# A change to a kernel

A Trainium2 kernel in raw Bass. Each change is traced through the code before it is run; then its result is given, and at the end why.

## The inputs

From the reference program:

~~~python
kernel_name = 'mk_gps_d1_gnn_r32_a1e355'
~~~

The reference program's inputs, by name, type and shape:

~~~text
x: float32 [3125, 256]
src: int32 [50000]
dst: int32 [50000]
edge_weight: float32 [50000]
L0_gnn_W: float32 [512, 256]
L0_gnn_b: float32 [256]
L0_mix_w_qkv: float32 [768, 256, 5]
L0_mix_bn_gamma: float32 [768]
L0_mix_bn_beta: float32 [768]
L0_mix_w_dw: float32 [768, 1, 5]
L0_mix_w_pw: float32 [768, 32, 1]
L0_mix_w_res: float32 [256, 512, 1]
L0_mix_b_res: float32 [256]
L0_ffn_Wr: float32 [256, 8]
L0_ffn_br: float32 [8]
L0_ffn_ln_g: float32 [8, 256]
L0_ffn_ln_b: float32 [8, 256]
L0_ffn_W1: float32 [8, 256, 1024]
L0_ffn_b1: float32 [8, 1024]
L0_ffn_W2: float32 [8, 1024, 256]
L0_ffn_b2: float32 [8, 256]
~~~

## The kernel

This version passes the check below. Parts that the changes do not touch are left out, as marked.

~~~python
from contextlib import ExitStack
import numpy as np
import concourse.bass as bass
from concourse import mybir
ALU = mybir.AluOpType
ACT = mybir.ActivationFunctionType
AX = mybir.AxisListType.X
F32 = mybir.dt.float32
# ... lines 9 to 14 stand in the diff
NT = N // T
EC = E // T
KC = 20
# ... lines 18 to 24 stand in the diff
EB = (EC * T + NT * 127) // 128
BQ = 104
assert EB <= 4 * BQ
SPARE = 4 * BQ * EG
MID = float(KG * GE // 2)
Q3 = 768
OC = Q3 // 128
NG = 16
TC = 500
NE, H = 8, 1024
TB = (2 * N + NE * 127) // 128
ZG = NE + 2
ZW = C + ZG
LA = [0, 3, 6, 9, 12, 13]
LN_ = 3
WIDE = 12
# ... lines 41 to 45 left out
AHEAD = 10
# ... lines 47 to 57 left out
MAXNORM = float(np.float32(1.0 - 1e-5))
REACH = float(np.arctanh(np.float64(MAXNORM)))
MIN_NORM = 1e-15
ATT_EPS = 1e-15
GR = 15
def need(eng, sem, count):
    if isinstance(count, int) and count <= 0:
        return
    eng.wait_ge(sem, count)
def over(eng, count, ring, body, ahead=0, peel=1):
    last = (count - ahead) // ring
    for t in range(min(peel * ring, count)):
        body(t, t % ring, t // ring)
    if last > peel:
        with eng.Fori(peel, last) as i:
            for s in range(ring):
# ... lines 74 to 79 stand in the diff
    with ExitStack() as ctx:
        def sb(name, shape, dt=F32):
            return ctx.enter_context(nc.sbuf_tensor(name, shape, dt))
        def sem(name):
            return ctx.enter_context(nc.semaphore(name))
        A = sb("arena_a", [128, OC * N])
        CC = sb("arena_c", [128, NT * C + 2 * N + GR * C])
        D = sb("arena_d", [128, 4 * H])
        ED = sb("arena_e", [128, 4 * H])
        X = sb("x", [128, NT, C])
        node = sb("node", [128, 4 * C])
        junk = [node[0:T, C * s:C * s + C] for s in range(2)]
        squares = node[0:T, 0:Q3]
        gnn2 = node[:, :].rearrange("p (k c) -> p k c", k=2)
        small = sb("small", [128, 1680])
        bn = sb("bn", [128, 50 * OC])
        def cutter(area):
            at = [0]
            def cut(n, dt=F32):
                a = area[:, at[0]:at[0] + n]
                at[0] += n
                return a if dt == F32 else a.bitcast(dt)
            return cut
        HC = A[:, :].rearrange("p (j n) -> p j n", j=OC)
# ... lines 104 to 106 left out
        S = CC[:, 0:2 * N]
        HT = S.rearrange("p (k n) -> p k n", k=2)
# ... lines 109 to 111 left out
        cut = cutter(small)
        iota, ident, tri, ones = [cut(128) for _ in range(4)]
# ... lines 114 to 129 left out
        prod = A[0:T, 0:NT * EC // 2].bitcast(F16).rearrange("p (t c k) -> p t c k", t=NT, c=KC)
        cut = cutter(A[:, NT * EC // 2:])
        same = cut((KC - 1) * EC // 2, BF16)[0:T, :].rearrange("p (s n) -> p s n", s=KC - 1)
        tile_c = cut(EC // 2, BF16)[0:T, :]
        pc = cut(EC)[0:T, :]
        e_q = cut(EC // 2, BF16)[0:T, :]
        member = A[0:T, NT * EC:NT * EC + NT * EC // 2].bitcast(BF16).rearrange("p (t c k) -> p t c k", t=NT, c=KC)
        cut = cutter(A)
        hotq = [cut(NQ * KC // 2, BF16)[0:T, :].rearrange("p (a q c) -> p a q c", q=NQ, c=2) for _ in range(2)]
        hotf = [cut(NF * NQ * KC // 2, BF16)[0:T, :].rearrange("p (a n c) -> p a n c", n=NF * NQ, c=2) for _ in range(2)]
        cut = cutter(A[:, 15000:])
        src_i, dst_i = [cut(EC, I32)[0:T, :] for _ in range(2)]
        w_e, src_f, tile_f, e1 = [cut(EC)[0:T, :] for _ in range(4)]
        zero = S[:, 3750:3750 + SPARE // BQ * GE * NF // 2]
        cut = cutter(A[:, 15000:])
# ... lines 145 to 147 left out
        cut = cutter(ED)
        field = cut(NF * EC // 2, BF16)[0:T, :].rearrange("p (f c) -> p f c", f=NF)
        iota_c = cut(128 * 4 // 2, BF16)[0:T, :].rearrange("p (n c) -> p n c", c=4)
        staged = cut(NK * GE * NF // 2)
        ebase = staged[0:T, 0:NT * NK // 2].bitcast(F16)
        stage = staged.bitcast(BF16).rearrange("p (k n) -> p k n", k=NK)
        didx = cut(NK, I32)
        keep_on = cut((NK - 1) * NT // 2 + 1, BF16)[:, 0:(NK - 1) * NT].rearrange("p (k t) -> p k t", t=NT)
        carry = [cut(GE * NF // 2, BF16)[0:NT, :] for _ in range(2)]
        gfirst_t = cut(NK)[0:NT, :]
        tile_row = ED[:, 4096 - BQ:4096].bitcast(I32)
        place_hot = A[0:NT, 10000:10000 + NK * 64].bitcast(BF16).rearrange("p (k n) -> p k n", k=NK)
        cut = cutter(ED)
        recs_raw = cut(4 * 128 * NF // 2, BF16)[0:BQ, :].rearrange("p (q e f) -> p q e f", q=4, f=NF)
        wcols = cut(4 * BQ)
        gix = cut(4 * BQ, I32)
        rowb = cut(2 * BQ, BF16)
        cut = cutter(ED)
# ... lines 166 to 174 stand in the diff
        epack = cut(1)[0:BQ, :]
        etile_i = cut(1, I32)[0:BQ, :]
        in_tile, in_chunk = [cut(NT * NK) for _ in range(2)]
        assert 2 * EC + 3 * NK * NT + 4 * NT + 6 <= 2700
        cut = cutter(R[:, GR * C - 256:])
        ident_b, tri_b, ones_b = [cut(64, BF16) for _ in range(3)]
        ident_h = cut(64, F16)
        cut = cutter(R)
        pa, pb = [cut(EC)[0:T, :] for _ in range(2)]
        e_p = bn[0:T, 40:40 + EC // 2].bitcast(BF16)
        cut = cutter(D)
        ng, gcum, gcum2, gfirst, koff, delta = [cut(NT * NK) for _ in range(6)]
        tot_b = cut(NT * NK // 2, BF16)[0:T, :]
        dest, over_, spare, keep = [cut(NK) for _ in range(4)]
        dumped = cut(NK)
        gtile, nblk, bcum = [cut(NT) for _ in range(3)]
        cut = cutter(D)
# ... lines 192 to 196 left out
        cut = cutter(D)
        oT = [cut(500).rearrange("p (k n) -> p k n", k=4) for _ in range(2)]
        osq = cut(512)[0:T, :]
        cut = cutter(bn)
# ... lines 201 to 203 left out
        cut = cutter(S)
# ... lines 205 to 209 left out
        b2f = ED[0:NE, 3660:3660 + C]
        cut = cutter(D)
        bhi, bmid, blo = [cut(C // 2, BF16)[0:NE, :] for _ in range(3)]
        zT = [cut(2 * T).rearrange("p (k n) -> p k n", k=2) for _ in range(2)]
        cut = cutter(D)
# ... lines 215 to 220 left out
        cut = cutter(D)
        gel = [cut(H) for _ in range(2)]
        W1b = [a.rearrange("p (k h) -> p k h", k=2) for a in (D[:, 2 * H:4 * H], ED[:, 0:2 * H])]
        xsb = [ED[:, 2880 + ZW * s:2880 + ZW * s + ZW] for s in range(4)]
        cut = cutter(A[:, NE * (2 * H + C // 2):])
        xeT = [cut(2 * 128).rearrange("p (k n) -> p k n", k=2) for _ in range(2)]
        ysb = [cut(C) for _ in range(2)]
        cut = cutter(ED)
# ... lines 229 to 240 left out
        cut = cutter(bn)
        fetch, home = [cut(TB, I32) for _ in range(2)]
# ... lines 243 to 247 left out
        expert_row = CC[:, NE * 8 * C:NE * 8 * C + TB].bitcast(I32)
        ps = ctx.enter_context(nc.psum_tensor("ps", [128, 8, 512], F32))
        psf = ps[:, :, :].rearrange("p b n -> p (b n)")
        def pair(b):
            return ps[0:T, 6 + b // 2 % 2, C * (b % 2):C * (b % 2) + C]
        ld_src, ld_edges, ld_w, ld_bd = sem("ld_src"), sem("ld_edges"), sem("ld_w"), sem("ld_bd")
        ld_x = [sem(f"ld_x{u}") for u in range(5)]
        ld_g = sem("ld_g")
        zeroed, bd_zeroed = sem("zeroed"), sem("bd_zeroed")
        filled = sem("filled")
        pool_c = sem("pool_c")
        dve_step, pool_step = sem("dve_step"), sem("pool_step")
        row_in = sem("row_in")
        row_out = sem("row_out")
        act_go = sem("act_go")
        mix_added, m_gb = sem("mixing_added"), sem("m_gb")
        mixed = sem("mixed")
        ft_ready, f2_ready = sem("ft_ready"), sem("f2_ready")
# ... lines 266 to 272 stand in the diff
        e_dest, e_hot, e_mm, e_stage = sem("edge_dest"), sem("edge_hot"), sem("edge_sort_mm"), sem("edge_staged")
        e_scat, e_tr, e_rec = sem("edge_scattered"), sem("edge_transposed"), sem("edge_records")
        etile_ready, tile_row_in = sem("etile_ready"), sem("tile_row_in")
        ln_ready, hb_ready = sem("ln_ready"), sem("hb_ready")
        tp_done, tp_evac = sem("tp_done"), sem("tp_evac")
        y_mm, y_ready, acc_ready, acc_init = sem("y_mm"), sem("y_ready"), sem("acc_ready"), sem("acc_init")
        y_out = [sem(f"y_stored{k}") for k in range(YB)]
        qk_mm, qk_act, qk_dve = sem("qk_mm"), sem("qk_act"), sem("qk_dve")
        bn_ready, hc_ready, bd_ready = sem("bn_ready"), sem("hc_ready"), sem("bd_ready")
        p_h, p_s, a_h, a_s, a_root = sem("mix_h"), sem("mix_s"), sem("mix_h_out"), sem("mix_s_out"), sem("mix_root")
        v_eps, a_den, v_at = sem("mix_eps"), sem("mix_den"), sem("mix_attention")
        p_tr, a_oT, a_sq, p_ft, a_out = sem("mix_tr"), sem("mix_oT"), sem("mix_sq"), sem("mix_ft"), sem("mix_out")
        recs_in = sem("recs_in")
        gix_ready = sem("gix_ready")
        gth = [sem(f"gathered{k}") for k in range(GR)]
        hot_ready, selm, g_mm, g_acc = sem("selection_hot"), sem("selection_ready"), sem("g_mm"), sem("g_acc")
# ... lines 289 to 294 left out
        l_hot, l_own, l_tile, l_mm, l_idx = sem("list_hot"), sem("list_owner"), sem("list_tile"), sem("list_mm"), sem("list_indices")
        w1_in, w2_in, b_in, b_split, b3_in = sem("w1_in"), sem("w2_in"), sem("b_in"), sem("b_split"), sem("b3_in")
        xs_in = [sem(f"xs_in{k}") for k in range(4)]
        m_xt, m_xe, m_g1, m_ge, m_g2, m_y = [sem("m_" + n) for n in ("xt", "xe", "g1", "ge", "g2", "y")]
        m_w1, dve_go = sem("m_w1"), sem("dve_go")
        gate_w = sem("gate_weights_ready")
        m_wc, m_xn = sem("m_wc"), sem("m_rows_normalised")
        added = sem("expert_added")
        block = ctx.enter_context(nc.Block())
        @block.sync
        def _(sp):
            x_t = io["x"].rearrange("(t p) c -> p t c", p=T)
            for u in range(5):
                sp.dma_start(X[0:112, 5 * u:5 * u + 5, :], x_t[0:112, 5 * u:5 * u + 5, :]).then_inc(ld_x[u], 16)
                sp.dma_start(X[112:T, 5 * u:5 * u + 5, :], x_t[112:T, 5 * u:5 * u + 5, :]).then_inc(ld_x[u], 16)
            for half in range(2):
# ... lines 311 to 317 stand in the diff
            sp.dma_start(b1T, io["b1T"]).then_inc(ld_w, 16)
            sp.dma_start(lng, io["ln_gT"].rearrange("(k p) e -> p k e", p=128)).then_inc(ld_w, 16)
            sp.dma_start(lnb, io["ln_bT"].rearrange("(k p) e -> p k e", p=128)).then_inc(ld_w, 16)
            y_t = io["y_d"].rearrange("(t p) c -> p t c", p=T)
            for t in range(NT):
                sp.wait_ge(y_ready, t + 1)
                sp.dma_start(y_t[:, t, :], ybuf[t % YB]).then_inc(y_out[t % YB], 16)
                if t == AHEAD + 4:
                    sp.wait_ge(etile_ready, 1)
                    sp.dma_start(tile_row[0:1, :], etile_i).then_inc(tile_row_in, 16)
                    sp.wait_ge(e_dest, 1)
                    sp.dma_start(wq, io["w_qT"].rearrange("(k p) c -> p k c", p=128)).then_inc(ld_w, 16)
                    sp.dma_start(dw, io["w_dw"]).then_inc(ld_w, 16)
                    sp.dma_start(gamma, io["bn_gamma"]).then_inc(ld_w, 16)
                    sp.dma_start(beta, io["bn_beta"]).then_inc(ld_w, 16)
                    sp.dma_start(wres, io["w_resT"].rearrange("(k p) c -> p k c", p=128)).then_inc(ld_w, 16)
                    sp.dma_start(bres, io["b_res"].partition_broadcast(T)).then_inc(ld_w, 16)
            sp.wait_ge(e_scat, 16 * NK)
            sp.dma_start(recs_raw.rearrange("p q e f -> p q (e f)")[:, 0:2, :],
                         io["rec_d"][0:SPARE, :].rearrange("(q p g) n -> p q (g n)", q=4, p=BQ)[:, 0:2, :]).then_inc(recs_in, 16)
# ... lines 338 to 365 left out
            sp.dma_start(z_t[112:T, :, C:ZW], gates[112:T, :, :]).then_inc(g_out, 16)
            for e in (5, 6):
                load_w2(e)
            out_t = io["out"][0:N, :].rearrange("(t p) c -> p t c", p=T)
            for u in range(5):
                t = 5 * u
                sp.dma_start(out_t[0:112, t:t + 5, :], X[0:112, t:t + 5, :]).then_inc(base_out, 16)
                sp.dma_start(out_t[112:T, t:t + 5, :], X[112:T, t:t + 5, :]).then_inc(base_out, 16)
        @block.gpsimd
        def _(pool):
            P = nc.gpsimd
            count = [0]
            def chain(ins):
                count[0] += 1
                ins.then_inc(pool_step, 1)
# ... lines 381 to 409 stand in the diff
            pool.wait_ge(e_groups, 1)
            pool.wait_ge(pool_c, 10)
            places = pcol.to_broadcast([128, NK])
            P.tensor_scalar(gcmp, gfirst_k, pcol, None, ALU.is_le)
            P.tensor_scalar(over_, gcum_k[:, :, NT - 1], pcol, None, ALU.is_le)
            chain(P.tensor_tensor(spare, spare, places, ALU.subtract))
            pool.wait_ge(e_part, 1)
            chain(P.tensor_tensor(over_[:, 0:NK - 1], over_[:, 0:NK - 1], dumped[:, 0:NK - 1], ALU.add))
            P.tensor_scalar(keep, over_, -1.0, 1.0, ALU.mult, ALU.add)
            chain(P.tensor_tensor(spare, spare, over_, ALU.mult))
            P.tensor_tensor(spare, spare, places, ALU.add)
            pool.wait_ge(e_small, 1)
            chain(P.tensor_tensor(delta_k, nblk.unsqueeze(1).to_broadcast([128, NK, NT]), step_k, ALU.subtract))
            P.tensor_copy(koff_k[:, :, 0:1], delta_k[:, :, 0:1])
            chain(P.tensor_tensor(koff_k[:, :, 1:NT], delta_k[:, :, 1:NT], delta_k[:, :, 0:NT - 1], ALU.subtract))
            chain(P.tensor_tensor(gcmp, gcmp, koff_k, ALU.mult))
            pool.sem_inc(e_offs, 1)
            for k in range(1, NK):
                P.tensor_scalar(place_hot[:, k, :], iota[0:NT, :], gfirst_t[:, k:k + 1], None, ALU.is_equal).then_inc(e_place, 1)
            pool.wait_ge(e_dest, 1)
            pool.wait_ge(filled, 16)
# ... lines 431 to 434 left out
            P.memset(bd, 0.0).then_inc(bd_zeroed, 1)
            for k in range(YB):
                pool.wait_ge(y_out[k], 16 * len(range(k, NT, YB)))
            pool.wait_ge(gix_ready, 1)
# ... lines 439 to 446 left out
            P.tensor_tensor(lg, oh1, wgt1.unsqueeze(2).to_broadcast(lift), ALU.mult)
            chain(P.tensor_tensor(cand, oh2, wgt2.unsqueeze(2).to_broadcast(lift), ALU.mult))
            P.tensor_tensor(gates[:, :, 0:NE], lg, cand, ALU.add).then_inc(g_ready, 1)
# ... lines 450 to 470 left out
        def _(pe):
            pe.wait_ge(e_mem, 1)
            for c in range(KC):
                mm = nc.tensor.matmul(ps[0:T, 0, 0:NT * NK], ident_b[0:T, 0:T], member[:, :, c, :], start=(c == 0), stop=(c == KC - 1))
            mm.then_inc(e_cnt, 1)
            pe.wait_ge(e_pairs, 1)
            for d in range(1, KC):
                lo = NK * d if d > 1 else 0
                nc.tensor.matmul(ps[0:T, 3, lo:EC], ident_b[0:T, 0:T], same[:, d - 1, lo:EC], start=(d == 1), stop=False)
# ... lines 480 to 483 left out
            def turn(t):
                pe.wait_ge(hb_ready, t + 1)
                need(pe, tp_evac, t - 1)
                for k in range(2):
                    mm = nc.tensor.transpose(ps[:, 4 - 2 * (t % 2), 128 * k:128 * k + T],
                                             hb[t % 2][:, 128 * k:128 * k + 128], ident[0:T, 0:T])
                mm.then_inc(tp_done, 1)
            def nodes(t):
# ... lines 492 to 494 left out
                for k in range(2):
                    mm = nc.tensor.matmul(ps[0:T, 5 + t % 3, :], HT[:, k, T * t:T * t + T], gnn2[:, k, :], start=(k == 0), stop=(k == 1))
                mm.then_inc(y_mm, 1)
            def tile(t):
                if t + 1 < NT:
                    turn(t + 1)
                nodes(t)
# ... lines 502 to 504 left out
            for u in range(5):
                pe.wait_ge(e_prod, u + 1)
                for t in range(5 * u, 5 * u + 5):
                    mm = nc.tensor.matmul(ps[0:T, 3, 0:EC], ident_h[0:T, 0:T], prod[:, t, :, :].rearrange("p c k -> p (c k)"),
                                          start=False, stop=(t == NT - 1))
            mm.then_inc(e_slot, 1)
            for t in range(EARLY, AHEAD):
                tile(t)
            for k in range(NK):
                pe.wait_ge(e_hot, k + 1)
                need(pe, e_stage, k - 1)
                for c in range(KC):
                    mm = nc.tensor.matmul(ps[:, k % 2, 0:NF * NQ], hotp[k % 2][:, c // 4, :, c % 4], hotf[k % 2][:, c // 2, :, c % 2],
                                          start=(c == 0), stop=(k == 0 and c == KC - 1))
                    if k >= 1 and c == KC // 2:
                        if k == 1:
                            pe.wait_ge(e_part, 1)
                            pe.wait_ge(e_read, 1)
                        pe.wait_ge(e_stage, k)
                        nc.tensor.matmul(ps[0:NT, 3, 0:NF * NQ], keep_on[:, k - 1, :], stage[:, k - 1, :], start=True, stop=True).then_inc(e_left, 1)
                if k >= 1:
                    pe.wait_ge(e_place, k)
                    pe.wait_ge(e_carry, k)
# ... lines 528 to 542 stand in the diff
            pe.wait_ge(y_ready, NT)
            pe.wait_ge(acc_ready, NT)
            def sum_edges(b):
                pe.wait_ge(gth[b % GR], 16 * (b // GR + 1))
                pe.wait_ge(selm, b + 1)
                if b % 2 == 0:
                    need(pe, g_acc, b - 2)
                nc.tensor.matmul(pair(b), sel[b % SR], ring[:, b % GR, :], start=True, stop=True).then_inc(g_mm, 1)
            pe.wait_ge(ld_w, 16 * 11)
            def project(n):
                i, j = n // OC, n % OC
                w = min(TC, N - i * TC)
                need(pe, qk_act, n - OC + 1)
                for k in range(2):
                    mm = nc.tensor.matmul(ps[:, j, 0:w], wq[:, k, 128 * j:128 * j + 128], HT[:, k, i * TC:i * TC + w],
                                          start=(k == 0), stop=(k == 1))
                mm.then_inc(qk_mm, 1)
# ... lines 560 to 565 left out
            def channel_rows(t):
# ... lines 567 to 569 left out
                for j in range(OC):
                    mm = nc.tensor.transpose(psf[0:T, 128 * j:128 * j + 128], HC[:, j, T * t:T * t + T], ident)
                mm.then_inc(p_h, 1)
            def channel_sums(t):
                pe.wait_ge(bd_ready, 1)
                need(pe, a_s, t)
                for j in range(OC):
                    mm = nc.tensor.matmul(psf[0:T, 1024 + 128 * j:1152 + 128 * j], HC[:, j, T * t:T * t + T], bd[:, j, :],
                                          start=True, stop=True)
                mm.then_inc(p_s, 1)
            def mix_transpose(t):
                pe.wait_ge(v_at, 5 * (t + 1))
                need(pe, a_oT, t)
                for k in range(4):
                    mm = nc.tensor.transpose(ps[:, 4, 128 * k:128 * k + T], o[t % 2][:, 128 * k:128 * k + 128], ident[0:T, 0:T])
                mm.then_inc(p_tr, 1)
            def mix_out(t):
                pe.wait_ge(a_oT, t + 1)
                need(pe, a_out, t)
                for k in range(4):
                    mm = nc.tensor.matmul(ps[0:T, 5, 0:C], oT[t % 2][:, k, :], wres[:, k, :],
                                          start=(k == 0), stop=(k == 3))
                mm.then_inc(p_ft, 1)
# ... lines 593 to 614 left out
            def logits(t):
                pe.wait_ge(z_T, t + 1)
                for k in range(2):
                    mm = nc.tensor.matmul(ps[0:T, 7, NE * t:NE * (t + WIDE)], zT[t % 2][:, k, :],
                                          Wr[:, k, :].unsqueeze(1).to_broadcast([128, WIDE, NE]), start=(k == 0), stop=(k == 1))
                mm.then_inc(z_lg, 1)
            def token_transposes(t):
                pe.wait_ge(n_x, t + 1)
                need(pe, z_T, t - 1)
                for k in range(2):
                    mm = nc.tensor.transpose(ps[:, t % 2, 128 * k:128 * k + T], X[0:T, t, 128 * k:128 * k + 128], ident[0:T, 0:T])
                mm.then_inc(z_tr, 1)
# ... lines 627 to 636 left out
            for g in range(len(LA) - 1):
# ... lines 638 to 640 left out
                for i in range(4 * LA[g], min(4 * LA[g + 1], 2 * NT)):
                    a = i // 4 - LA[g]
                    mm = nc.tensor.matmul(ps[:, 2, 0:2 * TB], lists[g % 2][:, a, :, i % 4],
                                          owner[g % 2][:, a, 1:3, :, i % 4].rearrange("p f b -> p (f b)"),
                                          start=(i == 0), stop=(i == 2 * NT - 1))
                mm.then_inc(l_mm, 1)
# ... lines 647 to 649 left out
            def ex_x(b, s, r):
                need(pe, m_xn, b + 1)
                need(pe, m_xe, 2 * b)
                for k in range(2):
                    mm = nc.tensor.transpose(ps[:, 6, 128 * k:128 * k + 128], xsb[s][:, 128 * k:128 * k + 128], ident)
                mm.then_inc(m_xt, 1)
            def ex_1(b, s):
# ... lines 657 to 659 left out
                for j in range(8):
                    for k in range(2):
                        mm = nc.tensor.matmul(psf[:, 1024 * s + 128 * j:1024 * s + 128 * j + 128],
                                              W1b[s][:, k, 128 * j:128 * j + 128], xeT[s][:, k, :],
                                              start=(k == 0), stop=(k == 1))
                mm.then_inc(m_g1, 1)
            def ex_2(b, s, e):
# ... lines 667 to 670 left out
                for k in range(8):
                    mm = nc.tensor.matmul(out, gel[s][:, 128 * k:128 * k + 128], W2[:, ds(e, 1), k, :], start=False, stop=(k == 7))
                mm.then_inc(m_g2, 1)
# ... lines 674 to 679 left out
                    ex_x(b + 1, (s + 1) % 4, r + (s + 1) // 4)
                if isinstance(b, int) and b == 1:
                    pe.wait_ge(w2_in, 16 * NE)
                if not isinstance(b, int) or b >= 1:
                    ex_2(b - 1, (s + 1) % 2, expert_of(b - 1))
            over(pe, TB, 4, experts, ahead=1)
            ex_2(TB - 1, (TB - 1) % 2, expert_of(TB - 1))
        @block.scalar
        def _(act):
            act.dma_start(src_i, io["src"].rearrange("(p c) -> p c", p=T)).then_inc(ld_src, 16)
            act.dma_start(dst_i, io["dst"].rearrange("(p c) -> p c", p=T)).then_inc(ld_edges, 16)
            act.dma_start(w_e, io["edge_weight"].rearrange("(p c) -> p c", p=T)).then_inc(ld_edges, 16)
            act.wait_ge(row_in, 1)
            nc.scalar.activation(nrm, tmpa, ACT.Sqrt).then_inc(row_out, 1)
            act.wait_ge(row_in, 2)
            nc.scalar.activation(tmpb, tmpa, ACT.Sqrt).then_inc(row_out, 1)
# ... lines 696 to 707 stand in the diff
                                     ACT.Copy).then_inc(tp_evac, 1)
            def nodes_out(t):
                act.wait_ge(y_mm, t + 1)
                need(act, y_out[t % YB], 16 * (t // YB))
                nc.scalar.activation(ybuf[t % YB], ps[0:T, 5 + t % 3, C:2 * C], ACT.Copy, scale=rs1[:, t:t + 1]).then_inc(y_ready, 1)
                nc.scalar.activation(ACC[:, t, :], ps[0:T, 5 + t % 3, 0:C], ACT.Copy, scale=rs1[:, t:t + 1]).then_inc(acc_ready, 1)
            def tile(t):
                if t + 2 < NT:
                    make_h(t + 2)
                if t + 1 < NT:
                    turn_out(t + 1)
                nodes_out(t)
            def stage_out(k):
                act.wait_ge(e_mm, k + 1)
                nc.scalar.activation(stage[:, k, :].rearrange("p (e f) -> p f e", f=NF),
                                     ps[:, k % 2, 0:NF * NQ].rearrange("p (f q) -> p f q", f=NF), ACT.Copy).then_inc(e_stage, 1)
            make_h(0)
            make_h(1)
            turn_out(0)
            for t in range(AHEAD):
                tile(t)
            def carry_out(k):
                act.wait_ge(e_left, k + 1)
                nc.scalar.activation(carry[k % 2].rearrange("p (f e) -> p f e", f=NF),
# ... lines 732 to 739 stand in the diff
            act.dma_start(recs_raw.rearrange("p q e f -> p q (e f)")[:, 2:4, :],
                          io["rec_d"][0:SPARE, :].rearrange("(q p g) n -> p q (g n)", q=4, p=BQ)[:, 2:4, :]).then_inc(recs_in, 16)
            act.wait_ge(gix_ready, 1)
            act.wait_ge(e_rec, 3)
            def select(b):
                if b >= EB:
                    return
                act.wait_ge(hot_ready, b // 8 + 1)
                need(act, g_mm, b - SR + 1)
                nc.scalar.activation(sel[b % SR], hot[b // 8 % 2][:, :, b % 8], ACT.Copy, scale=wcols[:, b:b + 1]).then_inc(selm, 1)
            def project_out(n):
                i, j = n // OC, n % OC
                w = min(TC, N - i * TC)
                act.wait_ge(qk_mm, n + 1)
                nc.scalar.activation(HC[:, j, i * TC:i * TC + w], ps[:, j, 0:w], ACT.Copy).then_inc(qk_act, 1)
            AH = 6
# ... lines 756 to 769 left out
            def rows_out(t):
                act.wait_ge(p_h, t + 1)
                need(act, v_at, 5 * (t - 1))
                h = psf[0:T, 0:Q3]
# ... lines 774 to 776 left out
            def sums_out(t):
                act.wait_ge(p_s, t + 1)
                s2 = psf[0:T, 1024:1024 + Q3]
# ... lines 780 to 854 left out
            def gelu(b, s, r):
# ... lines 856 to 858 left out
                for j in range(8):
                    ins = nc.scalar.activation(gel[s % 2][:, 128 * j:128 * j + 128],
                                               psf[:, 1024 * (s % 2) + 128 * j:1024 * (s % 2) + 128 * j + 128], ACT.Gelu,
# ... lines 862 to 873 left out
        def _(v):
            V = nc.vector
            count = [0]
            def chain(ins):
                count[0] += 1
                ins.then_inc(dve_step, 1)
                v.wait_ge(dve_step, count[0])
# ... lines 881 to 883 left out
            v.wait_ge(pool_c, 2)
            V.tensor_scalar(tri, iota, pcol, None, ALU.is_gt)
            V.tensor_scalar(tri_b, iota, pcol, None, ALU.is_gt)
            V.tensor_scalar(ident_b, iota, pcol, None, ALU.is_equal)
            V.tensor_scalar(ident_h, iota, pcol, None, ALU.is_equal)
            V.tensor_scalar(ident, iota, pcol, None, ALU.is_equal)
            v.wait_ge(ld_src, 16)
            chain(V.tensor_copy(src_f, src_i))
            chain(V.tensor_scalar(e1, src_f, 1.0 / T, down(T), ALU.mult, ALU.add))
            chain(V.tensor_scalar(tile_f, e1, ROUND, -ROUND, ALU.add, ALU.add))
            chain(V.tensor_copy(tile_c.rearrange("p (c k) -> p k c", c=KC), tile_f.rearrange("p (k c) -> p k c", k=NK)))
            for t in range(NT):
                hit = V.tensor_scalar(member[:, t, :, :].rearrange("p c k -> p (c k)"), tile_c, float(t), None, ALU.is_equal)
            hit.then_inc(e_mem, 1)
            V.memset(same[:, 0, 0:NK], 0.0)
# ... lines 899 to 908 stand in the diff
                    st = V.bn_stats(stats[:, t, :], X[0:T, t, :])
            chain(st)
            def layer_aggr():
                chain(V.tensor_tensor(tmpa, stats[:, :, 2], stats[:, :, 5], ALU.add))
                V.tensor_tensor(mean_, stats[:, :, 1], stats[:, :, 4], ALU.add)
                chain(V.tensor_tensor(tmpb, stats[:, :, 1], stats[:, :, 4], ALU.subtract))
                chain(V.scalar_tensor_tensor(tmpb, tmpb, 0.25, tmpb, ALU.mult, ALU.mult))
                chain(V.tensor_scalar(mean_, mean_, 0.5, None, ALU.mult))
                chain(V.scalar_tensor_tensor(var_, tmpa, 1.0 / C, tmpb, ALU.mult, ALU.add))
            layer_aggr()
            chain(V.tensor_scalar(tmpa, var_, LN_EPS, None, ALU.add))
            v.sem_inc(row_in, 1)
            tk = "p (t k) -> p t k"
            kt = "p (k t) -> p k t"
            v.wait_ge(e_cnt, 1)
            V.tensor_copy(tot_b, ps[0:T, 0, 0:NT * NK]).then_inc(e_totb, 1)
            v.wait_ge(row_out, 1)
            chain(V.reciprocal(rstd, nrm))
# ... lines 927 to 933 stand in the diff
            v.wait_ge(row_out, 2)
            chain(V.tensor_scalar(nrm, tmpb, MIN_NORM, None, ALU.max))
            chain(V.tensor_scalar(tmpb, nrm, MAXNORM, None, ALU.min))
            V.tensor_scalar(cc_, tmpb, -1.0, 1.0, ALU.mult, ALU.add)
            chain(V.tensor_scalar(tmpa, tmpb, 1.0, None, ALU.add))
            chain(V.reciprocal(cc_, cc_))
            V.tensor_tensor(tmpa, tmpa, cc_, ALU.mult).then_inc(row_in, 1)
            chain(V.tensor_tensor(sq_h, tmpb, tmpb, ALU.mult))
            chain(V.tensor_scalar(sq_s, sq_h, 0.2, 1.0 / 3, ALU.mult, ALU.add))
            chain(V.tensor_tensor(sq_s, sq_s, sq_h, ALU.mult))
            chain(V.tensor_scalar(sq_s, sq_s, 1.0, None, ALU.add))
            chain(V.reciprocal(nrm, nrm))
            v.wait_ge(row_out, 3)
            chain(V.scalar_tensor_tensor(s1, tmpc, 0.5, nrm, ALU.mult, ALU.mult))
            chain(V.tensor_tensor(sq_s, sq_s, s1, ALU.subtract))
# ... lines 949 to 954 left out
            below, before_ = in_tile, delta
            V.tensor_scalar(ng, gcum2, 1.0 / GE, up(GE), ALU.mult, ALU.add)
            chain(V.tensor_scalar(below, before_, 1.0 / GE, down(GE), ALU.mult, ALU.add))
            V.tensor_scalar(ng, ng, ROUND, -ROUND, ALU.add, ALU.add)
            chain(V.tensor_scalar(below, below, ROUND, -ROUND, ALU.add, ALU.add))
            chain(V.tensor_tensor(koff.rearrange("p (k t) -> p t k", k=NK), ng.rearrange(tk, t=NT), below.rearrange(tk, t=NT), ALU.subtract))
            chain(V.tensor_tensor_scan(gcum, in_chunk, koff, 0.0, ALU.mult, ALU.add))
            chain(V.tensor_tensor(gfirst, gcum, koff, ALU.subtract))
            chain(V.tensor_tensor(gcum2.rearrange(tk, t=NT), gfirst.rearrange("p (k t) -> p t k", k=NK), below.rearrange(tk, t=NT), ALU.subtract))
            chain(V.scalar_tensor_tensor(koff[0:T, :], gcum2[0:T, :], float(GE), before_[0:T, :], ALU.mult, ALU.add))
# ... lines 965 to 971 left out
            chain(V.tensor_scalar(nblk, ng_t[:, :, NK - 1], 1.0 / EG, up(EG), ALU.mult, ALU.add))
            chain(V.tensor_scalar(nblk, nblk, ROUND, -ROUND, ALU.add, ALU.add))
            chain(V.tensor_tensor_scan(bcum, nblk, nblk, 0.0, ALU.add, ALU.max))
            chain(V.tensor_tensor(nblk, bcum, nblk, ALU.subtract))
            chain(V.tensor_scalar(nblk, nblk, float(EG), None, ALU.mult))
            v.sem_inc(e_small, 1)
            chain(V.tensor_tensor(ng_t[:, :, 0:NK - 1], ng_t[:, :, 0:NK - 1], below_t[:, :, 1:NK], ALU.subtract))
# ... lines 979 to 982 left out
            own = in_chunk[0:NT, :].rearrange("p (k t) -> p k t", k=NK)
# ... lines 984 to 986 left out
            def slots(lo, hi):
                cols = slice(KC * lo, KC * hi)
                chain(V.tensor_scalar(pa.rearrange("p (k c) -> p k c", k=NK)[:, lo:hi, :],
                                      ps[0:T, 3, 0:EC].rearrange("p (c k) -> p k c", c=KC)[:, lo:hi, :], MID, None, ALU.add))
                chain(V.tensor_scalar(pb[:, cols], pa[:, cols], 1.0 / GE, down(GE), ALU.mult, ALU.add))
                chain(V.tensor_scalar(e_p[:, cols], pb[:, cols], ROUND, -ROUND, ALU.add, ALU.add))
                chain(V.scalar_tensor_tensor(e_q[:, cols], e_p[:, cols], -float(GE), pa[:, cols], ALU.mult, ALU.add))
            def block_tiles():
                nb = BQ
                v.wait_ge(pool_c, 10)
                chain(V.tensor_tensor(ecmp, jcol[0:nb, :].unsqueeze(2).to_broadcast([nb, 4, NT]),
                                      bcum[0:nb, :].unsqueeze(1).to_broadcast([nb, 4, NT]), ALU.is_ge))
                chain(V.tensor_reduce(etile, ecmp, AX, ALU.add))
                chain(V.tensor_scalar(etile, etile, NT - 1.0, None, ALU.min))
                chain(V.tensor_copy(epack, etile[:, 3:4]))
                for q in (2, 1):
# ... lines 1003 to 1009 stand in the diff
                h = k % 2
                need(v, e_mm, k - 1)
                V.tensor_tensor(hotp[h], e_p[:, cols].rearrange("p (a c) -> p a c", c=4).unsqueeze(2).to_broadcast([T, KC // 4, 128, 4]),
                                iota_c.unsqueeze(1).to_broadcast([T, KC // 4, 128, 4]), ALU.is_equal)
                two = [T, KC // 2, NQ, 2]
                chain(V.tensor_tensor(hotq[h], e_q[:, cols].rearrange("p (a c) -> p a c", c=2).unsqueeze(2).to_broadcast(two),
                                      iota_c[:, 0:NQ, 0:2].unsqueeze(1).to_broadcast(two), ALU.is_equal))
                for f in range(NF):
                    last = V.tensor_tensor(hotf[h][:, :, NQ * f:NQ * f + NQ, :], hotq[h],
                                           field[:, f, cols].rearrange("p (a c) -> p a c", c=2).unsqueeze(2).to_broadcast(two), ALU.mult)
                last.then_inc(e_hot, 1)
                if k == 1:
                    slots(2, NK)
                    v.sem_inc(e_read, 1)
                    v.wait_ge(e_offs, 1)
                    chain(V.tensor_reduce(dest, gcmp, AX, ALU.add))
                    chain(V.tensor_tensor(dest, dest, keep, ALU.mult))
                    V.tensor_tensor(didx, dest, spare, ALU.add).then_inc(e_dest, 1)
                if k == 2:
                    block_tiles()
            v.wait_ge(ld_g, 48)
            v.wait_ge(acc_ready, NT)
            v.wait_ge(e_scat, 16 * NK)
            HB = NT // 2
            def bias(lo, hi):
                V.tensor_tensor(ACC[:, lo:hi, :], ACC[:, lo:hi, :], bg[0:T, :].unsqueeze(1).to_broadcast([T, hi - lo, C]),
# ... lines 1036 to 1046 stand in the diff
            chain(V.tensor_tensor(w4, w4, psb[:, 4, :, :], ALU.add))
            chain(V.tensor_tensor(w4, w4, psb[:, 5, :, :], ALU.add))
            v.wait_ge(gix_ready, 1)
            v.sem_inc(e_rec, 3)
            def hots(n):
                if 8 * n >= EB:
                    return
                need(v, selm, min(8 * (n - 1), EB))
                V.tensor_tensor(hot[n % 2], rowb[:, 8 * n:8 * n + 8].unsqueeze(1).to_broadcast([128, T, 8]), iota_g,
                                ALU.is_equal).then_inc(hot_ready, 1)
            hots(0)
            hots(1)
            bias(HB, NT)
            v.wait_ge(tile_row_in, 16)
            v.wait_ge(acc_init, 2)
            rows = {}
            def digits(b):
                if b % 4 or b >= EB:
                    return
                packed = v.value_load(tile_row[0:1, b // 4:b // 4 + 1], min_val=0, max_val=32 ** 4 - 1)
                for i in range(min(4, EB - b)):
# ... lines 1068 to 1108 left out
            V.tensor_tensor(bnb, beta, bnb, ALU.subtract).then_inc(bn_ready, 1)
# ... lines 1110 to 1170 left out
            chain(V.tensor_tensor(b2f, b2f, bhi, ALU.subtract))
            chain(V.tensor_copy(bmid, b2f))
            chain(V.tensor_tensor(b2f, b2f, bmid, ALU.subtract))
# ... lines 1174 to 1212 left out
            V.tensor_scalar(late, iota[0:T, 0:T], pcol[0:T, :], None, ALU.is_le)
            V.tensor_copy(iota_4, iota[0:T, :].unsqueeze(2).to_broadcast([T, 128, 4]))
# ... lines 1215 to 1219 left out
            V.tensor_copy(tile_b[:, 0:2 * NT].rearrange("p (t c) -> p t c", c=2), iota[0:T, 0:NT].unsqueeze(2).to_broadcast([T, NT, 2]))
            V.tensor_scalar(emin, iota[0:T, 0:NE], -100.0, None, ALU.add)
            V.tensor_scalar(pone, pcol, 1.0, None, ALU.add)
            chain(V.tensor_scalar(ppad, pcol, float(N + 1), None, ALU.add))
# ... lines 1224 to 1238 left out
            chain(V.tensor_tensor(part, br[0:T, :].unsqueeze(1).to_broadcast(lift), part, ALU.subtract))
# ... lines 1240 to 1242 left out
            eidx = iota[0:T, 0:NE].unsqueeze(1).to_broadcast(lift)
# ... lines 1244 to 1254 left out
            V.tensor_tensor(e21, m2, m1, ALU.subtract).then_inc(row_in, 1)
# ... lines 1256 to 1262 left out
            V.tensor_tensor(pos, cs, ps[0:T, 0, 0:200], ALU.subtract)
            chain(V.tensor_tensor(adj8, bend, bexp, ALU.subtract))
# ... lines 1265 to 1294 left out
            def block_experts():
                chain(V.tensor_tensor(bcmp, iota[0:1, 0:TB].unsqueeze(2).to_broadcast([1, TB, NE]),
# ... lines 1297 to 1310 left out
            chain(V.scalar_tensor_tensor(lcol, ps[:, 2, TB:2 * TB], float(T), ocol, ALU.mult, ALU.add))
# ... lines 1312 to 1350 left out
def kernel(x, src, dst, edge_weight, L0_gnn_W, L0_gnn_b, L0_mix_w_qkv, L0_mix_bn_gamma, L0_mix_bn_beta,
# ... lines 1352 to 1370 left out
    io["rec_d"] = nc.dram_tensor("rec_d", (SPARE + NK * 128, GE * NF), BF16, kind="Internal").ap()
# ... lines 1372 to 1374 left out
~~~

## The check

Each version is built for the chip and then run in the instruction-level simulator with its race detector on. The run must end, and the outputs must be finite and agree with the reference within bounds. A version can fail by a data race, a semaphore race, a deadlock, NaN or inf, wrong values, a read of memory that it has not written, or a refusal by the build. The simulator fills memory that was never written with NaN and refuses most reads of bytes that still belong to an earlier tile.

## Change 1, to the kernel above

~~~diff
--- before.py
+++ after.py
@@ -9,6 +9,7 @@
 BF16 = mybir.dt.bfloat16
 F16 = mybir.dt.float16
 I32 = mybir.dt.int32
+I16 = mybir.dt.int16
 ds = bass.ds
 N, C, E = 3125, 256, 50000
 T = 125
@@ -18,7 +19,8 @@
 NK = EC // KC
 GE = 32
 NQ = GE
-NF = 6
+NF = 5
+CODE = 0x3000
 EG = 128 // GE
 KG = (KC * T + 2 * NT * (GE - 1)) // GE
 assert NK * KC == EC and KG <= 128
@@ -74,6 +76,8 @@
                 body(i * ring + s, s, i)
     for t in range(max(peel, last) * ring, count):
         body(t, t % ring, t // ring)
+def tiles_to(k):
+    return AHEAD + min((NT - AHEAD) * k // (NK - 1), NT - AHEAD)
 def mark(seg):
     return G1 + (EB - GT - G1) * seg // SEG
 def build(nc, io):
@@ -166,9 +170,8 @@
         hot = [cut(T * 4, BF16).rearrange("p (n c) -> p n c", c=8) for _ in range(2)]
         cut = cutter(ED[:, 2656:])
         sel = [cut(T) for _ in range(SR)]
-        sel_f = ED[:, 2656:2656 + 4 * BQ]
         cut = cutter(R)
-        bits_a, bits_b = [cut(EC, I32)[0:T, :] for _ in range(2)]
+        cut(2 * EC)
         gcmp = cut(NK * NT).rearrange("p (k t) -> p k t", k=NK)
         ecmp = cut(4 * NT)[0:BQ, :].rearrange("p (q t) -> p q t", q=4)
         etile = cut(4)[0:BQ, :]
@@ -266,7 +269,7 @@
         e_tile, e_mem, e_pairs, e_field = sem("edge_tiles"), sem("edge_members"), sem("edge_pairs"), sem("edge_fields")
         e_part, e_read, e_place = sem("edge_partial_groups"), sem("edge_places_read"), sem("edge_first_places")
         e_left, e_carry = sem("edge_groups_left"), sem("edge_groups_carried")
-        e_bits, e_offs = sem("edge_bits"), sem("edge_offsets")
+        e_offs = sem("edge_offsets")
         e_cnt, e_totb, e_pre = sem("edge_counts"), sem("edge_counts_copied"), sem("edge_prefixes")
         e_groups, e_small = sem("edge_groups"), sem("edge_tile_totals")
         e_prod, e_slot = sem("edge_products"), sem("edge_slots_summed")
@@ -311,7 +314,7 @@
                 sp.dma_start(gnn2[:, :, C * half:C * half + C],
                              io["gnn_W"][C * half:C * half + C, :].rearrange("(k p) c -> p k c", k=2)).then_inc(ld_g, 16)
             sp.dma_start(bg[0:T, :], io["gnn_b"].partition_broadcast(T)).then_inc(ld_g, 16)
-            sp.wait_ge(zeroed, 1 + 2 * (SPARE // BQ // EG))
+            sp.wait_ge(zeroed, 1 + SPARE // BQ // EG)
             sp.dma_start(io["rec_d"][0:SPARE, :].rearrange("(p j) f -> p (j f)", p=BQ), zero[0:BQ, :].bitcast(BF16)).then_inc(filled, 16)
             sp.dma_start(Wr, io["Wr"].rearrange("(k p) e -> p k e", p=128)).then_inc(ld_w, 16)
             sp.dma_start(br[0:T, :], io["br"].partition_broadcast(T)).then_inc(ld_w, 16)
@@ -381,29 +384,25 @@
                 pool.wait_ge(pool_step, count[0])
             P.iota(iota, [[1, 128]], base=0, channel_multiplier=0, allow_small_or_imprecise_dtypes=True).then_inc(pool_c, 1)
             P.iota(pcol, [[0, 1]], base=0, channel_multiplier=1, allow_small_or_imprecise_dtypes=True).then_inc(pool_c, 1)
-            P.memset(zero, 0.0).then_inc(zeroed, 1)
-            pool.wait_ge(zeroed, 1)
-            empty = zero.bitcast(BF16).rearrange("p (b g e f) -> p b (g e) f", g=EG, e=GE, f=NF)
-            for b in range(SPARE // BQ // EG):
-                P.iota(empty[:, b, :, 0], [[0, 128]], base=512 * b, channel_multiplier=0, allow_small_or_imprecise_dtypes=True).then_inc(zeroed, 1)
-                P.iota(empty[:, b, :, 1], [[1, 128]], base=0, channel_multiplier=0, allow_small_or_imprecise_dtypes=True).then_inc(zeroed, 1)
+            for mask, n in ((in_tile, NK), (in_chunk, NT)):
+                m3 = mask.rearrange("p (a b) -> p a b", b=n)
+                P.memset(m3[:, :, 0:1], 0.0).then_inc(pool_c, 1)
+                P.memset(m3[:, :, 1:n], 1.0).then_inc(pool_c, 1)
+            pool.wait_ge(ld_edges, 32)
+            chain(P.tensor_copy(field[:, 2, :], w_e))
+            chain(P.tensor_tensor(w_e, w_e, field[:, 2, :], ALU.subtract))
+            chain(P.tensor_copy(field[:, 3, :], w_e))
+            P.tensor_tensor(field[:, 4, :], w_e, field[:, 3, :], ALU.subtract).then_inc(e_field, 1)
             P.iota(jcol, [[1, 4]], base=0, channel_multiplier=4, allow_small_or_imprecise_dtypes=True).then_inc(pool_c, 1)
             P.iota(spare, [[128, NK]], base=SPARE, channel_multiplier=1,
                    allow_small_or_imprecise_dtypes=True).then_inc(pool_c, 1)
             P.iota(iota_c, [[1, 128], [0, 4]], base=0, channel_multiplier=0, allow_small_or_imprecise_dtypes=True).then_inc(pool_c, 1)
             P.iota(iota_g, [[1, T], [0, 8]], base=0, channel_multiplier=0, allow_small_or_imprecise_dtypes=True).then_inc(pool_c, 1)
-            for mask, n in ((in_tile, NK), (in_chunk, NT)):
-                m3 = mask.rearrange("p (a b) -> p a b", b=n)
-                P.memset(m3[:, :, 0:1], 0.0).then_inc(pool_c, 1)
-                P.memset(m3[:, :, 1:n], 1.0).then_inc(pool_c, 1)
-            pool.wait_ge(ld_edges, 32)
-            pool.wait_ge(e_bits, 2)
-            P.tensor_copy(field[:, 1, :], bits_a)
-            P.tensor_copy(field[:, 0, :], bits_b)
-            chain(P.tensor_copy(field[:, 3, :], w_e))
-            chain(P.tensor_tensor(w_e, w_e, field[:, 3, :], ALU.subtract))
-            chain(P.tensor_copy(field[:, 4, :], w_e))
-            P.tensor_tensor(field[:, 5, :], w_e, field[:, 4, :], ALU.subtract).then_inc(e_field, 1)
+            P.memset(zero, 0.0).then_inc(zeroed, 1)
+            pool.wait_ge(zeroed, 1)
+            empty = zero.bitcast(I16).rearrange("p (b g e f) -> p b (g e) f", g=EG, e=GE, f=NF)
+            for b in range(SPARE // BQ // EG):
+                P.iota(empty[:, b, :, 0], [[1, 128]], base=CODE + 512 * b, channel_multiplier=0, allow_small_or_imprecise_dtypes=True).then_inc(zeroed, 1)
             kt = "p (k t) -> p k t"
             gfirst_k, gcum_k, koff_k, delta_k = [a.rearrange(kt, k=NK) for a in (gfirst, gcum, koff, delta)]
             step_k = gcum2.rearrange("p (t k) -> p k t", t=NT)
@@ -528,15 +527,15 @@
                     mm = nc.tensor.matmul(ps[:, k % 2, 0:NF * NQ], place_hot[:, k, :],
                                           carry[(k - 1) % 2], start=False, stop=True)
                 mm.then_inc(e_mm, 1)
-                if AHEAD + k < NT:
-                    tile(AHEAD + k)
+                for t in range(tiles_to(k), tiles_to(k + 1)):
+                    tile(t)
             pe.wait_ge(e_stage, NK)
             pe.wait_ge(recs_in, 32)
-            psb = psf[:, 0:NF * 256].bitcast(BF16).rearrange("p (f n) -> p f n", f=NF)
+            psb = psf[:, 0:6 * 256].bitcast(BF16).rearrange("p (f n) -> p f n", f=6)
             for f in range(NF):
                 for q in range(4):
-                    mm = nc.tensor.transpose(psb[:, f, 128 * q:128 * q + BQ], recs_raw[:, q, :, f], ident_b[0:BQ, 0:BQ])
-                if f == 1:
+                    mm = nc.tensor.transpose(psb[:, f + (f > 0), 128 * q:128 * q + BQ], recs_raw[:, q, :, f], ident_b[0:BQ, 0:BQ])
+                if f == 0:
                     mm.then_inc(e_tr, 1)
             mm.then_inc(e_tr, 1)
             pe.wait_ge(e_rec, 3)
@@ -696,12 +695,13 @@
             act.wait_ge(row_in, 3)
             nc.scalar.activation(tmpc, tmpa, ACT.Ln).then_inc(row_out, 1)
             act.wait_ge(ln_ready, 1)
-            act.wait_ge(filled, 16)
             def make_h(t):
                 need(act, tp_done, t - 1)
                 nc.scalar.activation(hb[t % 2], X[0:T, t, :], ACT.Identity, bias=hbias[:, t:t + 1],
                                      scale=scl[:, t:t + 1]).then_inc(hb_ready, 1)
             def turn_out(t):
+                if t == 5:
+                    act.wait_ge(filled, 16)
                 act.wait_ge(tp_done, t + 1)
                 nc.scalar.activation(HT[:, :, T * t:T * t + T],
                                      ps[:, 4 - 2 * (t % 2), 0:256].rearrange("p (k n) -> p k n", k=2)[:, :, 0:T],
@@ -732,8 +732,8 @@
                                      ps[0:NT, 3, 0:NF * NQ].rearrange("p (e f) -> p f e", f=NF), ACT.Copy).then_inc(e_carry, 1)
             for k in range(NK):
                 stage_out(k)
-                if AHEAD + k < NT:
-                    tile(AHEAD + k)
+                for t in range(tiles_to(k), tiles_to(k + 1)):
+                    tile(t)
                 if k + 1 < NK:
                     carry_out(k)
             act.wait_ge(e_scat, 16 * NK)
@@ -899,10 +899,9 @@
             for d in range(1, KC):
                 pair_ = V.tensor_tensor(same[:, d - 1, NK * d:EC], tile_c[:, NK * d:EC], tile_c[:, 0:EC - NK * d], ALU.is_equal)
             pair_.then_inc(e_pairs, 1)
-            V.scalar_tensor_tensor(field[:, 2, :], tile_f, -float(T), src_f, ALU.mult, ALU.add).then_inc(e_field, 1)
+            V.scalar_tensor_tensor(field[:, 1, :], tile_f, -float(T), src_f, ALU.mult, ALU.add).then_inc(e_field, 1)
             v.wait_ge(ld_edges, 32)
-            V.tensor_scalar(bits_a, dst_i, 127, None, ALU.bitwise_and).then_inc(e_bits, 1)
-            V.tensor_scalar(bits_b, dst_i, -128, None, ALU.bitwise_and).then_inc(e_bits, 1)
+            V.tensor_scalar(field[:, 0, :].bitcast(I16), dst_i, float(CODE), None, ALU.add).then_inc(e_field, 1)
             for u in range(5):
                 v.wait_ge(ld_x[u], 32)
                 for t in range(5 * u, 5 * u + 5):
@@ -927,7 +926,7 @@
             chain(V.tensor_tensor(tmpa, var_, rstd, ALU.mult))
             V.scalar_tensor_tensor(tmpa, tmpa, float(C), rstd, ALU.mult, ALU.mult).then_inc(row_in, 1)
             v.wait_ge(e_pre, 1)
-            v.wait_ge(pool_c, 10)
+            v.wait_ge(pool_c, 6)
             chain(V.tensor_tensor_scan(gcum2, in_tile, ps[:, 2, 0:NT * NK], 0.0, ALU.mult, ALU.add))
             chain(V.tensor_tensor(delta, gcum2, ps[:, 2, 0:NT * NK], ALU.subtract))
             gcum_k, gfirst_k = gcum.rearrange(kt, k=NK), gfirst.rearrange(kt, k=NK)
@@ -1003,7 +1002,8 @@
                     chain(V.scalar_tensor_tensor(epack, epack, 32.0, etile[:, q:q + 1], ALU.mult, ALU.add))
                 V.scalar_tensor_tensor(etile_i, epack, 32.0, etile[:, 0:1], ALU.mult, ALU.add).then_inc(etile_ready, 1)
             v.wait_ge(e_slot, 1)
-            v.wait_ge(e_field, 2)
+            v.wait_ge(e_field, 3)
+            v.wait_ge(pool_c, 10)
             slots(0, 2)
             for k in range(NK):
                 cols = slice(KC * k, KC * k + KC)
@@ -1036,11 +1036,9 @@
                                 ALU.add).then_inc(acc_init, 1)
             bias(0, HB)
             v.wait_ge(e_tr, 1)
-            psb = psf[:, 0:NF * 256].bitcast(BF16).rearrange("p (f q n) -> p f q n", f=NF, q=4)[:, :, :, 0:BQ]
+            codes, psb = [psf[:, 0:6 * 256].bitcast(d).rearrange("p (f q n) -> p f q n", f=6, q=4)[:, :, :, 0:BQ] for d in (I16, BF16)]
             w4, row4, gix4 = [a.rearrange("p (q n) -> p q n", q=4) for a in (wcols, rowb, gix)]
-            high4 = sel_f.rearrange("p (q n) -> p q n", q=4)
-            chain(V.tensor_copy(high4, psb[:, 0, :, :]))
-            V.tensor_tensor(gix4, high4, psb[:, 1, :, :], ALU.add).then_inc(gix_ready, 1)
+            V.tensor_scalar(gix4, codes[:, 0, :, :], -float(CODE), 0.0, ALU.add, ALU.max).then_inc(gix_ready, 1)
             v.wait_ge(e_tr, 2)
             V.tensor_copy(row4, psb[:, 2, :, :])
             chain(V.tensor_copy(w4, psb[:, 3, :, :]))
~~~

### Trace

1. The hunks in order:
- `I16` is added. `NF` goes 6→5 and `CODE = 0x3000` is new.
- `tiles_to(k)` is a new schedule.
- `sel_f` goes; `bits_a`/`bits_b` become `cut(2 * EC)` in `R`.
- Semaphore `e_bits` goes.
- SP waits `zeroed` at `1 + SPARE // BQ // EG`.
- Pool: masks and weight split move first, then the iotas, then `zero` with one int16 iota per `b`.
- PE: tiles by `tiles_to`; transposes go to `psb[:, f + (f > 0)]`, and `e_tr` rises after `f == 0`.
- ACT: the `filled` wait moves to `turn_out(5)`; tiles by `tiles_to`.
- DVE: `field` 1 and `field` 0, `pool_c` 6 then 10, `e_field` 3, `gix4` decoded from PSUM as int16.

2. Sizes. EC = 400, NK = 20, NT = 25, SPARE = 4·104·4 = 1664. `zero` has 1664/104·32·5/2 = 1280 words. The fill DMA takes 16 rows of 160 bf16 per partition, 2560 bf16 = 1280 words, so they match. `empty` splits 2560 as 4·(4·32)·5. ED: `field` 0–1000, `iota_c` to 1256, `staged` to 2856, `didx` to 2876, `keep_on` to 3114, `carry` to 3274, `gfirst_t` to 3294; `tile_row` stays at 3992. `field`, `staged` and `carry` shrank; `iota_c`, `didx`, `keep_on` and `gfirst_t` keep their sizes and at most move down. `hotf` is 1600 words = 10·160·2 bf16. `ebase` needs 250 words of 1600.

3. Does the downward shift create an overlap? `recs_raw` is 0–1280, `wcols` to 1696, `gix` to 2112, `rowb` to 2320, below `sel` at 2656. The printed `hot` pair takes 0–1000, written after `e_tr` 2, when every transpose has read `recs_raw`. `gix` and `wcols` lie over `stage`, but DVE waits `e_scat, 16 * NK` before them, so the scatters have read it. `recs_raw` lies over `field`, `iota_c` and a little of `stage`; both loads sit behind the same `e_scat` wait, and the last scatter depends on the last `e_mm` and `e_hot`. Other ED views lie in left-out lines.

4. Is the code exact? dst ≤ 3124, so the code is 12288 to 15412, 0x3C34. As bf16 the exponent field is 96 to 120: normal, finite and positive. DVE adds in fp32, exact below 2^24, and writes int16 through `field[:, 0, :].bitcast(I16)`. The `hotf` product is 0 or value·1.0. Each group slot receives one edge, so the fp32 PSUM sum adds only zeros; the placed carry fills other slots. ACT `Copy` back to bf16 returns the same bits. The PE transpose writes its input dtype uncast, as the Trainium skill's PSUM page states.

5. Is the decode right? `codes[:, 0, :, :]` is int16 in PSUM. The PSUM page lets VectorE read any dtype at a multiple of its size. Adding -12288 gives dst. An empty slot inside a stored group holds 0, gives -12288, and `ALU.max` with 0.0 makes index 0, with weight 0. Filler records hold 12288+512b+i, at most 13951, decoding to at most 1663 < 3125: the same index the old pair summed to. No fetch leaves the table.

6. Is every transposed plane the one read? f = 0,1,2,3,4 go to planes 0,2,3,4,5. DVE reads codes 0, `row4` 2, `w4` 3 then 4 and 5. Fields 1 and 2–4 are the row and the weight parts. Plane 1 is neither written nor read. Each plane is 256 words, so plane 0 is in bank 0 and plane 2 begins bank 1. After `e_tr` 1 DVE reads bank 0 while PE writes banks 1 and 2: no bank collision. Each transpose writes 104 two-byte elements, even and 4-byte aligned (128·q·2 bytes), which the pairing rule requires.

7. Pool increments. `pool_c`: two iotas give 2, four memsets 6, then `jcol`, `spare`, `iota_c`, `iota_g` give 10. DVE's `v.wait_ge(pool_c, 6)` precedes the scan with `in_tile`; that covers the masks, including `in_chunk`. `iota_c` is first read in the hot loop, behind the new wait for 10; `jcol` has its own wait. Hidden DVE lines between could read a later iota, but none printed there does; `iota` and `pcol` were covered by 2.

8. `e_field`: DVE row +1, DVE code +1, Pool's last subtract +1. Total 3, wait 3, so all three are required. The weight chain is copy→2, subtract, copy→3, subtract→4, each dependency held by `chain`. Pool waits `ld_edges, 32`, the total of both loads. Dropping `e_bits` is sound because Pool no longer reads the bit arrays; `pa`/`pb` share only DVE program history there. `w_e` may be reused by later A views, but DVE writes the hot buffers after `e_field` 3.

9. `zeroed`: memset 1 and four iotas make 5; SP waits 1+1664/104/4 = 5. The iotas write disjoint `b` and follow `pool.wait_ge(zeroed, 1)`. Their output starts on 2-byte boundaries at a 10-byte step, and the largest value fits int16. The Trainium skill gives `iota` to GPSIMD and states no int16 bar.

10. Can HT overwrite `zero` before the fill DMA has read it? `zero` is S 3750–5030. `turn_out(t)` writes 125t.. and 3125+125t... For t = 4 the second half ends at 3750, exclusive, and the first half ends at 625. t = 5 starts at 3750, and `if t == 5: act.wait_ge(filled, 16)` stands before it. Even the k = 0 half at t = 24 ends at 3125. The wait is reached in `tile(4)`, since it calls `turn_out(t + 1)`; Pool and SP reach the fill without anything from the tile loop, so no cycle forms.

11. Did the removed early wait protect PSUM bank 2, used by `turn(1)`? DVE's scan and subtract of `ps[:, 2, 0:NT * NK]` are chained and complete before DVE's third `row_in`. That precedes the `row_out` 3 work behind the final row scale. ACT waits `row_in` 3 itself before `make_h`, and `turn` waits `hb_ready`. Bank 2 is therefore read first. `hb`'s address is left out.

12. `tiles_to`: k=0 gives 10, k=1 gives 10, k=2 gives 11 (30//19=1), k=6 gives 14, k=7 gives 15, k=18 gives 24, k=19 and k=20 give 25. Tiles 10–24 run once each; k=0, 4, 9, 14 and 19 run none. PE and ACT use the same ranges in the same place, after matmul group k and after `stage_out(k)`. For k=1 PE needs `e_stage` 1 and `e_carry` 1; ACT gives both, `carry_out(0)` needing `e_left` 1, issued before PE waits for the carry. SP pauses at t=14, reached at k=6, on `etile_ready` and `e_dest`. DVE raises those at k=2 and k=1, so no cycle arises there.

13. Does the later tile 24 collide with the record transposes? `turn(23)` uses bank 2, and its evacuation precedes `stage_out(19)` on ACT's FIFO. PE waits `e_stage, NK` before touching banks 0–2. `nodes` use 5–7, and `turn(24)` bank 4. Closed.

14. Weighing: no printed access fails. The riskiest is the early HT write against `zero`, closed by `if t == 5` with `act.wait_ge(filled, 16)`; next is the integer code as bf16, closed by its range 0x3000–0x3C34. Residual doubt lies in hidden views and iota dtype acceptance. The forecast is a pass.

Verdict before the run: it passes the check (chance of passing: 87 in 100).

### Result

The version passed the check. It also gave the right result on a Trainium2 chip.

## Why change 1 passed

A near version failed with a data race:

~~~text
PsumBankConflict: PSUM bank conflict (core 0): DVE READ(ps) and the earlier PE WRITE(ps) both use PSUM bank 0, partitions 0-31, and nothing orders them: the earlier instruction is PE instruction #612 and engine DVE is only synchronized with PE instructions through #608.
Prior Instruction I-3395 :  PE Matmult out=[dt.bfloat16@ps_set+896:[[8192, 128], [1, 104]]] in=[dt.bfloat16@arena_c_set+32468:[[32980, 104], [1, 104]], dt.bfloat16@arena_e_set+1921:[[8192, 104], [5, 128]]] start_tensor_calc=True stop_tensor_calc=True is_transpose=True tile_size=(128, 128) tile_position=(0, 0) 
[cut]
~~~

From that version to this one:

~~~diff
--- before.py
+++ after.py
@@ -532,8 +532,8 @@
             pe.wait_ge(e_stage, NK)
             pe.wait_ge(recs_in, 32)
-            psb = psf[:, 0:NF * 256].bitcast(BF16).rearrange("p (f n) -> p f n", f=NF)
+            psb = psf[:, 0:6 * 256].bitcast(BF16).rearrange("p (f n) -> p f n", f=6)
             for f in range(NF):
                 for q in range(4):
-                    mm = nc.tensor.transpose(psb[:, f, 128 * q:128 * q + BQ], recs_raw[:, q, :, f], ident_b[0:BQ, 0:BQ])
+                    mm = nc.tensor.transpose(psb[:, f + (f > 0), 128 * q:128 * q + BQ], recs_raw[:, q, :, f], ident_b[0:BQ, 0:BQ])
                 if f == 0:
                     mm.then_inc(e_tr, 1)
@@ -1037,12 +1037,12 @@
             bias(0, HB)
             v.wait_ge(e_tr, 1)
-            codes, psb = [psf[:, 0:NF * 256].bitcast(d).rearrange("p (f q n) -> p f q n", f=NF, q=4)[:, :, :, 0:BQ] for d in (I16, BF16)]
+            codes, psb = [psf[:, 0:6 * 256].bitcast(d).rearrange("p (f q n) -> p f q n", f=6, q=4)[:, :, :, 0:BQ] for d in (I16, BF16)]
             w4, row4, gix4 = [a.rearrange("p (q n) -> p q n", q=4) for a in (wcols, rowb, gix)]
             V.tensor_scalar(gix4, codes[:, 0, :, :], -float(CODE), 0.0, ALU.add, ALU.max).then_inc(gix_ready, 1)
             v.wait_ge(e_tr, 2)
-            V.tensor_copy(row4, psb[:, 1, :, :])
-            chain(V.tensor_copy(w4, psb[:, 2, :, :]))
-            chain(V.tensor_tensor(w4, w4, psb[:, 3, :, :], ALU.add))
+            V.tensor_copy(row4, psb[:, 2, :, :])
+            chain(V.tensor_copy(w4, psb[:, 3, :, :]))
             chain(V.tensor_tensor(w4, w4, psb[:, 4, :, :], ALU.add))
+            chain(V.tensor_tensor(w4, w4, psb[:, 5, :, :], ALU.add))
             v.wait_ge(gix_ready, 1)
             v.sem_inc(e_rec, 3)
~~~

The easiest break is PSUM bank 0. `mm.then_inc(e_tr, 1)` fires after `f == 0`, and DVE then decodes `codes[:, 0, :, :]` while PE goes on transposing. A bank holds 512 fp32 words, and a plane is 256 words (512 bf16), so planes 0 and 1 share bank 0. The destination `psb[:, f + (f > 0), ...]` leaves plane 1 unused: f = 1 goes to plane 2, the start of bank 1, and planes 2 to 5 fill banks 1 and 2.

The near version wrote `psb[:, f, ...]`. Its message names PE #612, output offset 896 = 512 + 384, which is plane 1, q = 3. Its input offset 1921 = 3·640 + 1, which is field 1. DVE was synchronised only through #608, four transposes earlier, the last of field 0. The message names the write and bank 0. The read is likely the `gix4` decode, since that one follows `e_tr` 1.

The earlier kernel raised the first `e_tr` after `f == 1`, when both planes of bank 0 were done.

The rule is in the message and on the PSUM page: two engines on one bank × 32-partition quadrant must be ordered, even at disjoint columns. The page measured a chip error and wrong data for such collisions; the near version on a chip is not run.

The trace in hindsight. The forecast was right. Step 6 decided it: with 256-word planes, plane 0 stays in bank 0 and "plane 2 begins bank 1", so the early DVE decode meets no PE write; the near version's message confirms that risk. The final ranking put the HT write over `zero` first and the integer code next, while the near version broke at the bank split; step 6 had closed it anyway. Steps 3, 7 and 11 leaned partly on left-out lines: other ED views, hidden reads of the iotas, and the address of `hb`. The pass settles the doubt about an int16 `iota` output for build and simulator, and the right result on the chip settles it there for this kernel.

To carry over. When a change moves a semaphore increment earlier among PE writes to packed PSUM planes, map each plane to its 2 KiB bank and check that no later PE write falls in the bank that the released engine reads.
